# GpSimd list scatters: carry instructions put behind pacing waits, carry numbering recounted, and the per-slot scatter schedule regrouped

A Trainium2 kernel in raw Bass, reviewed for correctness before it was run.

## The reference

~~~python
import numpy as np
import jax
import jax.numpy as jnp
def _softmax(x, axis=-1):
    return jax.nn.softmax(x, axis=axis)
def _gelu(x):
    return jax.nn.gelu(x, approximate=True)
def _silu(x):
    return jax.nn.silu(x)
def _sigmoid(x):
    return jax.nn.sigmoid(x)
def _layernorm(x, axis=-1, eps=1e-05):
    m = jnp.mean(x, axis=axis, keepdims=True)
    v = jnp.var(x, axis=axis, keepdims=True)
    return (x - m) / jnp.sqrt(v + eps)
def _scatter_add(tgt, idx, src, axis=0):
    return tgt.at[idx].add(src)
def _segment_sum(src, seg, n):
    return jax.ops.segment_sum(src, seg, n)
kernel_name = 'mk_flamingo_gated_d1_seqx_r2_0bf9e9'
def setup_inputs(seed: int=0):
    np.random.seed(seed)
    _w = jnp.asarray
    def _rec_inputs():
        import jax
        import jax.numpy as jnp
        _rk = jax.random.key(seed)
        x = 7.22e-05 + 1 * jax.random.normal(jax.random.fold_in(_rk, 1), (16, 256, 1024), jnp.float32)
        _lenS = 256 - jax.random.randint(jax.random.fold_in(_rk, 7), (16,), 0, max(1, 256 // 4) + 1, jnp.int32)
        _lenS2 = 256 - jax.random.randint(jax.random.fold_in(_rk, 8), (16,), 0, max(1, 256 // 4) + 1, jnp.int32)
        _ctx_512P = jax.random.normal(jax.random.fold_in(_rk, 11), (16, 16, 256), jnp.float32)
        _ctx_512c = jax.random.dirichlet(jax.random.fold_in(_rk, 511), 0.3 * jnp.ones((16,), jnp.float32), (16, 256))
        _ctx_512t = jnp.einsum('bsk,bkd->bsd', _ctx_512c, _ctx_512P)
        _ctx_512t = _ctx_512t * jax.lax.rsqrt(jnp.mean(jnp.square(_ctx_512t)) + 1e-12) * 0.953939
        ctx_512 = -0.000514642 + 1.00011 * (_ctx_512t + 0.3 * jax.random.normal(jax.random.fold_in(_rk, 611), (16, 256, 256), jnp.float32))
        _g = jax.random.normal(jax.random.fold_in(_rk, 9001), (2, 1), jnp.float32)
        _g = jnp.sign(_g) * jnp.maximum(jnp.abs(_g), 1.0) + (_g == 0) * 1.0
        g_xattn = _g[0]
        g_ffn = _g[1]
        return (x, ctx_512, g_xattn, g_ffn)
    x, ctx_512, g_xattn, g_ffn = _rec_inputs()
    def _L0_xattn_setup():
        import jax, jax.numpy as jnp
        import numpy as np
        B, S, E = (2, 1024, 1024)
        QH, KVH = (32, 8)
        D = E // QH
        G = QH // KVH
        DROPOUT = 1.0
        key = jax.random.key(seed)
        k1, k2, k3 = jax.random.split(key, 3)
        q = jax.random.normal(k1, (B, S, E), dtype=jnp.float32)
        k = jax.random.normal(k2, (B, S, E // G), dtype=jnp.float32)
        v = jax.random.normal(k3, (B, S, E // G), dtype=jnp.float32)
        return {'q': q, 'k': k, 'v': v}
    _L0_xattn_all = _L0_xattn_setup()
    _L0_xattn_in = {k: v for k, v in _L0_xattn_all.items() if k in ()}
    del _L0_xattn_all
    def _L0_ffn_setup():
        import jax, jax.numpy as jnp
        import numpy as np
        B, S, H = (2, 512, 1024)
        I = 512
        E = 32
        Z = 32
        K = 8
        SCALE = 1.5
        CAP = 512
        EPS = 1e-20
        def _moe_forward(x, w_cls, bias, w_gate_up, w_down):
            T = x.shape[0] * x.shape[1]
            xf = x.reshape(T, H)
            logits = xf.astype(jnp.float32) @ w_cls.T
            scores = jax.nn.softmax(logits, axis=-1)
            _, topk_idx = jax.lax.top_k(scores + bias[None, :], K)
            w = jnp.take_along_axis(scores, topk_idx, axis=-1)
            w = w / (w.sum(-1, keepdims=True) + EPS) * SCALE
            routed = topk_idx < E
            w_r = jnp.where(routed, w, 0.0)
            w_z = jnp.where(routed, 0.0, w)
            N = T * K
            flat_ids = jnp.where(routed, topk_idx, E).reshape(-1)
            x_exp = jnp.repeat(xf, K, axis=0)
            order = jnp.argsort(flat_ids)
            ids_s = flat_ids[order]
            counts = jax.ops.segment_sum(jnp.ones(N, jnp.int32), flat_ids, num_segments=E + 1)
            starts = jnp.cumsum(counts) - counts
            pos = jnp.arange(N) - starts[ids_s]
            buf = jnp.zeros((E, CAP, H), xf.dtype).at[ids_s, pos].set(x_exp[order], mode='drop')
            gu = jnp.einsum('ech,ehf->ecf', buf, w_gate_up)
            g, u = jnp.split(gu, 2, axis=-1)
            act = jax.nn.silu(g) * u
            y = jnp.einsum('eci,eih->ech', act, w_down)
            valid = (ids_s < E) & (pos < CAP)
            y_tok = jnp.where(valid[:, None], y[jnp.clip(ids_s, 0, E - 1), jnp.clip(pos, 0, CAP - 1)], 0.0)
            y_exp = jnp.zeros((N, H), xf.dtype).at[order].set(y_tok).reshape(T, K, H)
            routed_out = jnp.einsum('tk,tkh->th', w_r, y_exp)
            out = routed_out * (1.0 + w_z.sum(-1, keepdims=True))
            return out.reshape(x.shape)
        key = jax.random.key(seed)
        ks = jax.random.split(key, 5)
        x = jax.random.normal(ks[0], (B, S, H), jnp.float32)
        w_cls = jax.random.normal(ks[1], (E + Z, H), jnp.float32) / np.float32(np.sqrt(H))
        bias = jax.random.normal(ks[2], (E + Z,), jnp.float32) * 0.02
        w_gate_up = jax.random.normal(ks[3], (E, H, 2 * I), jnp.float32) * 0.02
        w_down = jax.random.normal(ks[4], (E, I, H), jnp.float32) * 0.02
        return {'x': x, 'w_cls': w_cls, 'bias': bias, 'w_gate_up': w_gate_up, 'w_down': w_down}
    _L0_ffn_all = _L0_ffn_setup()
    _L0_ffn_in = {k: v for k, v in _L0_ffn_all.items() if k in ('w_cls', 'bias', 'w_gate_up', 'w_down')}
    del _L0_ffn_all
    return {'x': x, 'ctx_512': ctx_512, 'g_xattn': g_xattn, 'g_ffn': g_ffn, 'L0_ffn_w_cls': _L0_ffn_in['w_cls'], 'L0_ffn_bias': _L0_ffn_in['bias'], 'L0_ffn_w_gate_up': _L0_ffn_in['w_gate_up'], 'L0_ffn_w_down': _L0_ffn_in['w_down']}
def reference(x, ctx_512, g_xattn, g_ffn, L0_ffn_w_cls, L0_ffn_bias, L0_ffn_w_gate_up, L0_ffn_w_down):
    import jax
    import jax.numpy as jnp
    def _L0_xattn_ref(q, k, v):
        import jax, jax.numpy as jnp
        import numpy as np
        B, S, E = (2, 1024, 1024)
        QH, KVH = (32, 8)
        D = E // QH
        G = QH // KVH
        DROPOUT = 1.0
        b, s, _ = q.shape
        qh = q.reshape(b, s, KVH, G, D).transpose(0, 2, 3, 1, 4)
        kh = k.reshape(b, s, KVH, D).transpose(0, 2, 1, 3)
        vh = v.reshape(b, s, KVH, D).transpose(0, 2, 1, 3)
        scale = 1.0 / jnp.sqrt(jnp.float32(D))
        scores = jnp.einsum('bkgsd,bktd->bkgst', qh, kh) * scale
        attn = jax.nn.softmax(scores, axis=-1) / DROPOUT
        out = jnp.einsum('bkgst,bktd->bkgsd', attn, vh)
        return out.transpose(0, 3, 1, 2, 4).reshape(b, s, E)
    def _L0_ffn_ref(x, w_cls, bias, w_gate_up, w_down):
        import jax, jax.numpy as jnp
        import numpy as np
        B, S, H = (2, 512, 1024)
        I = 512
        E = 32
        Z = 32
        K = 8
        SCALE = 1.5
        CAP = 512
        EPS = 1e-20
        def _moe_forward(x, w_cls, bias, w_gate_up, w_down):
            T = x.shape[0] * x.shape[1]
            xf = x.reshape(T, H)
            logits = xf.astype(jnp.float32) @ w_cls.T
            scores = jax.nn.softmax(logits, axis=-1)
            _, topk_idx = jax.lax.top_k(scores + bias[None, :], K)
            w = jnp.take_along_axis(scores, topk_idx, axis=-1)
            w = w / (w.sum(-1, keepdims=True) + EPS) * SCALE
            routed = topk_idx < E
            w_r = jnp.where(routed, w, 0.0)
            w_z = jnp.where(routed, 0.0, w)
            N = T * K
            flat_ids = jnp.where(routed, topk_idx, E).reshape(-1)
            x_exp = jnp.repeat(xf, K, axis=0)
            order = jnp.argsort(flat_ids)
            ids_s = flat_ids[order]
            counts = jax.ops.segment_sum(jnp.ones(N, jnp.int32), flat_ids, num_segments=E + 1)
            starts = jnp.cumsum(counts) - counts
            pos = jnp.arange(N) - starts[ids_s]
            buf = jnp.zeros((E, CAP, H), xf.dtype).at[ids_s, pos].set(x_exp[order], mode='drop')
            gu = jnp.einsum('ech,ehf->ecf', buf, w_gate_up)
            g, u = jnp.split(gu, 2, axis=-1)
            act = jax.nn.silu(g) * u
            y = jnp.einsum('eci,eih->ech', act, w_down)
            valid = (ids_s < E) & (pos < CAP)
            y_tok = jnp.where(valid[:, None], y[jnp.clip(ids_s, 0, E - 1), jnp.clip(pos, 0, CAP - 1)], 0.0)
            y_exp = jnp.zeros((N, H), xf.dtype).at[order].set(y_tok).reshape(T, K, H)
            routed_out = jnp.einsum('tk,tkh->th', w_r, y_exp)
            out = routed_out * (1.0 + w_z.sum(-1, keepdims=True))
            return out.reshape(x.shape)
        return _moe_forward(x, w_cls, bias, w_gate_up, w_down)
    x = x + jnp.tanh(g_xattn[0]) * _L0_xattn_ref(_layernorm(x, axis=-1), ctx_512, ctx_512)
    x = x + jnp.tanh(g_ffn[0]) * _L0_ffn_ref(_layernorm(x, axis=-1), L0_ffn_w_cls, L0_ffn_bias, L0_ffn_w_gate_up, L0_ffn_w_down)
    return x
_drawn_inputs = setup_inputs
def setup_inputs(seed=0):
    import zlib
    import numpy as np
    out = dict(_drawn_inputs(seed))
    spreads = {}
    factors = {}
    for name, (base, spread) in spreads.items():
        noise = np.random.default_rng([zlib.crc32(name.encode()), seed]).standard_normal(out[name].shape)
        drawn = base * np.exp(spread * noise) if base else spread * noise
        out[name] = jnp.asarray(drawn.astype(out[name].dtype))
    for name, factor in factors.items():
        out[name] = (out[name] * factor).astype(out[name].dtype)
    return out
~~~

## The kernel before

This version passed the check below.

Parts that the change does not touch are left out, as marked.

~~~python
from contextlib import ExitStack
import concourse.bass as bass
from concourse import mybir
F32 = mybir.dt.float32
F16 = mybir.dt.float16
I32 = mybir.dt.int32
U32 = mybir.dt.uint32
ALU = mybir.AluOpType
ACT = mybir.ActivationFunctionType
AXX = mybir.AxisListType.X
P = 128
D = 32
G = 4
KV = 8
NH = G * KV
S = 256
T2 = S // P
H = NH * D
KB = H // P
NROUTED = 32
NALL = 64
TOPK = 8
CAP = 512
CT = CAP // P
FF = 512
FB = FF // P
ROUTE_SCALE = 1.5
LN_EPS = 1e-5
ROUTE_EPS = 1e-20
XS_SCALE = 64.0
C_SCALE = 16.0
W_SCALE = 256.0
A_SCALE = 32.0
M_SCALE = 32768.0
VW = 2 * D
NO_SLOT = float(1 << 20)
FILLS = ["K0", "Q0", "X1", "Q1", "M1", "X2", "Q2", "X3", "K1", "Q3", "L", "Q4", "Q5", "M0", "Q6", "C", "Q7", "X0"]
CHUNKS = FB + 2
HALF = 1024
BLOCK_ORDER = (1, 2, 3, 0)
Y_BANK = (4, 0, 2, 4)
FREE = 2
Y_FREE = 8
class Tally:
    def __init__(self, engine, sem, base=0):
        self.engine, self.sem, self.base, self.n = engine, sem, base, 0
    def add(self, instruction):
        instruction.then_inc(self.sem, 1)
        self.n += 1
        return self.base + self.n
    def wait(self, value=None):
        self.engine.wait_ge(self.sem, self.base + self.n if value is None else value)
    def close(self, steps):
        assert self.n == steps, (self.n, steps)
def gated_block_kernel(nc, x, ctx_512, g_xattn, g_ffn, w_cls, bias, w_gate_up, w_down, out, nb=16, ne=NROUTED):
    ntok = nb * S
    x_v = x.rearrange("b (t p) h -> b p t h", p=P)
    c_v = ctx_512.rearrange("b (t p) h -> b p t h", p=P)
# ... lines 59 to 62 left out
    pairs = nc.dram_tensor("pairs", [ntok, 2 * H], F16).ap()
    lists = nc.dram_tensor("lists", [NROUTED * CAP, 2], I32).ap()
# ... lines 65 to 67 left out
    with ExitStack() as whole:
        stack = [whole]
        def sb(name, shape, dt=F32):
            return stack[-1].enter_context(nc.sbuf_tensor(name, shape, dt))
        def sem(name):
            return whole.enter_context(nc.semaphore(name))
        psum = whole.enter_context(nc.psum_tensor("psum", [P, 8, 512], F32))
# ... lines 75 to 81 left out
        qs = sb("qs", [98, 2, NH, S], F16)
        ks = sb("ks", [98, 2, KV, S], F16)
        prob = sb("prob", [P, 8, G * S])
        xr = sb("xr", [P, T2, H])
        xn = sb("xn", [P, T2, H])
        cx = sb("cx", [P, T2, KV, D])
        kd = sb("kd", [P, T2, KV, 96], F16)
        vf = sb("vf", [P, 2, T2, KV, VW])
        ot = sb("ot", [P, 2, G // 2, S])
        mx = sb("mx", [P, T2, NH])
# ... lines 92 to 114 left out
        slot0 = sb("slot0", [P, NROUTED])
        token = sb("token", [P, T2, TOPK])
        lg = sb("lg", [P, T2, NALL])
        lmax = sb("lmax", [P, T2])
# ... lines 119 to 123 left out
        biased = sb("biased", [P, T2, NALL])
        top = sb("top", [P, T2, TOPK])
        topi = sb("topi", [P, T2, TOPK], U32)
        topf = sb("topf", [P, T2, TOPK])
        left = sb("left", [P, T2, NALL])
        mask = sb("mask", [P, T2, NALL], F16)
# ... lines 130 to 137 left out
        carry = sb("carry", [P, NROUTED])
        hot = sb("hot", [P, T2, TOPK, NROUTED])
        pick = sb("pick", [P, 2, T2, TOPK, NROUTED])
        picked = sb("picked", [P, 2, T2 * TOPK])
        dest = sb("dest", [P, 2, T2 * TOPK], I32)
        entry = sb("entry", [P, 2, T2 * TOPK, 2], I32)
        wcraw = at[0:NALL, 0].rearrange("p h d -> p (h d)")
        wcpair = prob[0:NALL, 0, :].bitcast(F16).rearrange("p (u h) -> p u h", u=2)
# ... lines 146 to 163 left out
        X_BANK = (5, 7)
# ... lines 165 to 202 left out
        t_full, t_free = sem("t_full"), sem("t_free")
        v_full, v_free = sem("v_full"), sem("v_free")
        o_full, o_free = sem("o_full"), sem("o_free")
        x2_ready = sem("x2_ready")
# ... lines 207 to 219 left out
        def on(b, lag):
            return not isinstance(b, int) or 0 <= b + lag < nb
        def at_step(b, n):
            return isinstance(b, int) and b == n
        def fills_of(step):
            lag = {"K": 1, "Q": 1, "M": 1, "X": -2, "L": -2, "C": -2}
            return [f for f in FILLS if on(step, {"M1": 0, "X0": -1}.get(f, lag[f[0]]))]
        def nth_fill(step, name):
            if isinstance(step, int):
                return sum(len(fills_of(i)) for i in range(-2, step)) + fills_of(step).index(name) + 1
            return nth_fill(2, name) + len(FILLS) * (step - 2)
        def of_p(b, name):
            return nth_fill(b - 1, name)
        def of_r(b, name):
            return nth_fill(b + 1 if name == "X0" else b + 2, name)
        def fill_m(b, hf):
            return nth_fill(b, "M1") if hf else of_p(b, "M0")
        def x_bank(name, b):
            n = nth_fill(b, name) if isinstance(b, int) else nth_fill(2, name)
            return n % 2
        def before(name, b):
            if isinstance(b, int):
                return (nth_fill(b, name) - 1) // 2
            return (nth_fill(2, name) - 1) // 2 + len(FILLS) // 2 * (b - 2)
        def step_p(b, name):
            return b if name == "M1" else b - 1
        def step_r(b, name):
            return b + 1 if name == "X0" else b + 2
        def nth_norm1(b):
            return 2 * b - 2 + (max(0, 3 - b) if isinstance(b, int) else 0)
        def nth_norm2(b):
            return 2 * b + 5 - (max(0, b + 4 - nb) if isinstance(b, int) else 0)
        def loops(eng, step, hinted=None, lead=3):
            for b in range(-2, lead):
                step(b, b % 2)
            trips = (nb - 3 - lead) // 2
            with (nc.Fori(0, trips, engines=[hinted], hint_back_edge=True) if hinted else eng.Fori(0, trips)) as i:
                step(2 * i + lead, 1)
                step(2 * i + lead + 1, 0)
            for b in range(nb - 3, nb + 3):
                step(b, b % 2)
        def early(b):
            return isinstance(b, int) and b >= nb
        def is_first(b):
            return isinstance(b, int) and b == 0
        def loops2(eng, step):
            step(0, 0, False)
# ... lines 267 to 276 left out
        def _(sp):
# ... lines 278 to 289 left out
            def load_v(b, par):
                if not (isinstance(b, int) and b < 2):
                    sp.wait_ge(v_full, 8 * (b - 1))
                for t in range(T2):
                    sp.dma_start(vf[:, par, t, :, 0:D],
# ... lines 295 to 312 left out
            def step(b, par):
# ... lines 314 to 325 left out
                if on(b, -1):
                    store_pairs(b - 1)
                if at_step(b, nb - 1):
                    sp.wait_ge(x_full, of_p(nb - 1, "Q7"))
                    for i in range(4):
                        weights(0, i)
                if at_step(b, nb):
                    sp.wait_ge(t_full, 32 * nb)
                    for i in range(4, CHUNKS):
                        weights(0, i)
            def weights(e, i):
                if not is_first(e):
                    if i < FB:
                        sp.wait_ge(wgu_lo, 2 * FB * (e - 1) + 2 * (i + 1))
                    else:
                        sp.wait_ge(wdn_lo, 2 * (e - 1) + i - FB + 1)
                if i < FB:
                    for h in range(2):
                        sp.dma_start(wraw[:, i, h * HALF:(h + 1) * HALF].rearrange("p (k f) -> p k f", k=KB),
                                     gu_v[e][:, :, h, i * P:(i + 1) * P]).then_inc(w_in[i], 16)
                else:
                    for h in range(2):
                        sp.dma_start(wraw[:, i, h * 1024:(h + 1) * 1024].rearrange("p (k f) -> p k f", k=FB // 2),
                                     dn_v[e][:, 2 * h:2 * h + 2, (i - FB) * 512:(i - FB + 1) * 512]).then_inc(w_in[i], 16)
            def get_slots(e, par):
                if not (isinstance(e, int) and e < 2):
                    sp.wait_ge(added, 16 * CT * (e - 1))
                sp.dma_start(slots[:, par], lists_v[e]).then_inc(slots_in[par], 16)
            loops(sp, step)
            for half_out in lists_out:
                sp.wait_ge(half_out, 8 * T2 * TOPK * nb)
            sp.wait_ge(stage1, 4)
            sp.wait_ge(x2_out, 16 * nb)
            sp.wait_ge(pairs_out, 16 * nb)
            def get_gslots(e, par):
                if isinstance(e, int) and e == 2:
                    first_wait(sp)
                elif not (isinstance(e, int) and e < 2):
                    sp.wait_ge(gathered, 16 * CT * (e - 2))
                sp.dma_start(gslots[:, par], lists_v[e]).then_inc(gslots_in[par], 16)
            get_gslots(0, 0)
            get_gslots(1, 1)
            get_slots(0, 0)
            def step2(e, par, last):
                if is_first(e):
                    first_wait(sp)
                if not last:
                    for i in (0, 1):
                        weights(e + 1, i)
                if not isinstance(e, int) or e + 2 < ne:
                    get_gslots(e + 2, par)
                if not last:
                    get_slots(e + 1, 1 - par)
                    for i in (2, FB, 3, FB + 1):
                        weights(e + 1, i)
            loops2(sp, step2)
            sp.wait_ge(added, 16 * CT * ne)
        @block.gpsimd
        def _(pool):
            def const(ins):
                ins.then_inc(pool_order, 1)
                pool_n[0] += 1
                pool.wait_ge(pool_order, pool_n[0])
            pool_n = [0]
            const(pool.iota(empty[:], pattern=[[0, NROUTED * CT], [0, 2]], base=int(NO_SLOT), channel_multiplier=0))
            pool.memset(ident[:], 0.0).then_inc(consts, 1)
            pool.wait_ge(consts, 1)
            const(pool.affine_select(out=ident[:], in_=ident[:], compare_op=ALU.not_equal, fill=1.0, base=0,
                                     pattern=[[-1, P]], channel_multiplier=1))
            const(pool.memset(ones[:], 1.0))
            const(pool.memset(identf[:], 0.0))
            const(pool.affine_select(out=identf[:], in_=identf[:], compare_op=ALU.not_equal, fill=1.0, base=0,
                                     pattern=[[-1, P]], channel_multiplier=1))
            const(pool.memset(vf[:, :, :, :, D:], 1.0))
            const(pool.affine_select(out=tri[:], in_=ones[:], compare_op=ALU.is_gt, fill=0.0, base=0,
                                     pattern=[[1, P]], channel_multiplier=-1))
            const(pool.iota(iota_e[:], pattern=[[1, NROUTED]], base=0, channel_multiplier=0,
                            allow_small_or_imprecise_dtypes=True))
            const(pool.iota(slot0[:], pattern=[[CAP, NROUTED]], base=-int(NO_SLOT), channel_multiplier=0,
                            allow_small_or_imprecise_dtypes=True))
            const(pool.iota(token[:], pattern=[[P, T2], [0, TOPK]], base=0, channel_multiplier=1,
                            allow_small_or_imprecise_dtypes=True))
            const(pool.memset(half[:], -0.5))
            const(pool.memset(spare[:, 3:4], 0.0))
            const(pool.memset(carry[:], 0.0))
            const(pool.memset(ks[96:98, :, :, :], M_SCALE))
            pool.memset(half[:], -0.5).then_inc(consts, 1)
            pool.wait_ge(consts, 2)
            n0 = pool_n[0]
            def carry_wait(n):
                pool.wait_ge(pool_order, n0 + n)
                pool.tensor_tensor(spare[:, 2:3], spare[:, 3:4], spare[:, 3:4], ALU.mult).then_inc(pool_order, 1)
            def power(which, n):
                pool.wait_ge(var_ready, n)
                pool.tensor_tensor(rstd[:, which], veps[:, which], half[:], ALU.pow).then_inc(rstd_ready, 1)
            def norm1(b):
                power(0, nth_norm1(b))
            def norm2(b):
                power(1, nth_norm2(b))
            def low_q(b, par, t):
                pool.wait_ge(qhi_ready, 4 * b + 2 * t + 2)
                pool.wait_ge(xn_ready, b + 1)
                pool.tensor_tensor(qd[:, par, t, :, 2, :], xn[:, t].rearrange("p (h d) -> p h d", d=D),
                                   qd[:, par, t, :, 0, :], ALU.subtract).then_inc(qlo_ready, 1)
            def scatter(b, par, n0, n1):
                if n0 == 0:
                    if is_first(b):
                        pool.wait_ge(lists_set, 16)
                    pool.wait_ge(entry_ready, b + 1)
                    carry_wait(b)
                for n in range(n0, min(n1, T2 * TOPK)):
                    pool.indirect_dma_start(
                        out=lists, out_offset=bass.IndirectOffsetOnAxis(ap=dest[:, par, n:n + 1].bitcast(U32), axis=0),
                        in_=entry[:, par, n, :], in_offset=None, bounds_check=NROUTED * CAP - 1,
                        oob_is_err=False).then_inc(lists_out[par], 16)
            def step(b, par):
                for kv in range(KV):
                    if kv == 0 and on(b, 2):
                        norm1(b + 2)
                    if not early(b) and on(b, -3) and (kv >= 3 or on(b, -4)):
                        pool.wait_ge(v_full, 8 * b + kv - 2)
                    if kv < 3 and on(b, -4) and not early(b):
                        scatter(b - 4, par, 10 + 2 * kv, 12 + 2 * kv)
                    if kv == 2 and at_step(b, nb):
                        scatter(b - 3, 1 - par, 0, 10)
                    if kv == 3 and on(b, -1):
                        norm2(b - 1)
                    if kv in (2, 3) and on(b, 2):
                        low_q(b + 2, par, kv - 2)
                    if kv == 3 and at_step(b, nb):
                        scatter(b - 3, 1 - par, 10, T2 * TOPK)
                    elif kv >= 3 and on(b, -3) and (at_step(b, nb - 1) or early(b)) and not at_step(b, nb):
                        scatter(b - 3, 1 - par, 3 * kv - 9, 3 * kv - 6 if kv < KV - 1 else T2 * TOPK)
                    elif kv >= 3 and on(b, -3) and not early(b):
                        scatter(b - 3, 1 - par, 2 * kv - 6, 2 * kv - 4)
            loops(pool, step, lead=5)
            for half_out in lists_out:
                pool.wait_ge(half_out, 8 * T2 * TOPK * nb)
            pool.memset(slots[:], 0).then_inc(stage1, 1)
            pool.wait_ge(stage1, 4)
            pool.wait_ge(pairs_out, 16 * nb)
            pool.wait_ge(x2_out, 16 * nb)
            pool.wait_ge(xg_clear, 1)
            n0 += nb
            def gather(e, par):
                pool.wait_ge(gslots_in[par], 8 * e + 16 if par == 0 else 8 * (e + 1))
                if not is_first(e):
                    pool.wait_ge(gt_full, 8 * e)
                carry_wait(e if isinstance(e, int) and e < 2 else (CT + 1) * (e - 2) + 2)
                for c in range(CT):
                    pool.indirect_dma_start(
                        out=xg[:, c].rearrange("p a h -> p (a h)"), out_offset=None, in_=pairs,
                        in_offset=bass.IndirectOffsetOnAxis(ap=gslots[:, par, c, 0:1].bitcast(U32), axis=0),
                        bounds_check=ntok - 1, oob_is_err=False).then_inc(first_in[c] if is_first(e) else gathered, 16)
            def add(e, par, last):
                pool.wait_ge(slots_in[par], 8 * e + 16 if par == 0 else 8 * (e + 1))
                if not is_first(e):
                    pool.wait_ge(added, 16 * CT * e)
                for i, c in enumerate(BLOCK_ORDER):
                    pool.wait_ge(y_free, 8 * e + 2 * (i + 1) + Y_FREE)
                    carry_wait((CT + 1) * e + i + 3 - (max(0, e + 3 - ne) if isinstance(e, int) else 0))
                    pool.indirect_dma_start(
                        out=o_rows, out_offset=bass.IndirectOffsetOnAxis(ap=slots[:, par, c, 0:1].bitcast(U32), axis=0),
                        in_=ys[:, c, :], in_offset=None, bounds_check=ntok - 1, oob_is_err=False,
                        compute_op=ALU.add).then_inc(added, 16)
            def step2(e, par, last):
                if not isinstance(e, int) or e + 2 < ne:
                    gather(e + 2, par)
                add(e, par, last)
            gather(0, 0)
            gather(1, 1)
            loops2(pool, step2)
            pool.wait_ge(added, 16 * CT * ne)
        @block.scalar
        def _(act):
            act.wait_ge(small_in, 64)
            act.activation(tgate[:], gates[:], ACT.Tanh).then_inc(setup_act, 1)
            act.activation(wcpair[:, 0, :], wcraw, ACT.Copy, scale=W_SCALE).then_inc(setup_act, 1)
            act.wait_ge(consts, 2)
            def hi_q(b, par, t):
                if t == 0:
                    act.wait_ge(nmr_ready, nth_norm1(b))
                    if not (isinstance(b, int) and b < 2):
                        act.wait_ge(x_full, of_p(b - 2, "Q7"))
                for c in range(2):
                    act.activation(qd[:, par, t, :, c, :], x1[:, t].rearrange("p (h d) -> p h d", d=D), ACT.Identity,
                                   scale=rstd[:, 0, t:t + 1], bias=nmr[:, 0, t:t + 1]).then_inc(qhi_ready, 1)
            def hi_k(b):
                act.wait_ge(cx_in, 16 * (b + 1))
                if not is_first(b):
                    act.wait_ge(x_full, of_p(b - 1, "K1"))
                for c in (0, 2):
                    act.activation(kd[:, :, :, c * D:(c + 1) * D], cx[:], ACT.Copy, scale=C_SCALE).then_inc(khi_ready, 1)
            def hi_x(b, t):
                if t == 0:
                    act.wait_ge(nmr_ready, nth_norm2(b))
                    if not is_first(b):
                        act.wait_ge(x_full, of_r(b - 1, "X3"))
                        act.wait_ge(pairs_out, 16 * b)
                    act.wait_ge(qlo_ready, 2 * min(b + 4, nb) if isinstance(b, int) else 2 * (b + 4))
                for to in (xs[:, t, 0, :], xn[:, t]):
                    act.activation(to, x2[:, t], ACT.Identity, scale=rstd[:, 1, t:t + 1],
                                   bias=nmr[:, 1, t:t + 1]).then_inc(xhi_ready, 1)
            def k_stack(b, par, u):
                act.wait_ge(x_full, of_p(b, f"K{u}"))
                x = x_bank(f"K{u}", b - 1)
                act.activation(ks[0:96, par, 4 * u:4 * u + 4, :].rearrange("p k s -> p (k s)"), ps_x16[x][0:96, :],
                               ACT.Copy).then_inc(x_free[x], 1)
            def q_stack(b, par, kv):
# ... lines 535 to 554 left out
            def exps(b, kv, tt):
                u = (2 * kv + tt) % 8
                if tt == 0 and not (is_first(b) and kv < 4):
                    act.wait_ge(v_full, 8 * b + kv - 3)
                for pr in range(2):
                    act.wait_ge(t_full, 32 * b + 4 * kv + 2 * tt + pr + 1)
                    act.activation(prob[:, u, 512 * pr:512 * pr + 512], ps_t[:, pr], ACT.Exp,
                                   scale=1.0 / (XS_SCALE * C_SCALE * float(D) ** 0.5)).then_inc(t_free, 1)
            def take_heads(b, kv):
                n = 8 * b + kv
                act.wait_ge(v_full, n + 1)
                if not (isinstance(n, int) and n < 2):
                    act.wait_ge(o_full, n - 1)
                act.activation(ot[:, kv % 2], ps_v, ACT.Copy).then_inc(v_free, 1)
            def gu_hi(e, j, h):
                n = FB * e + j
                act.wait_ge(w_in[j], 32 * (e + 1))
                if not (isinstance(n, int) and n < 2):
                    act.wait_ge(gu_full, 2 * (n - 2) + h + 1)
                act.activation(wgu[:, j % 2, h, 0], wraw[:, j, h * HALF:(h + 1) * HALF], ACT.Copy,
# ... lines 575 to 580 left out
            def step(b, par):
                for kv in range(KV):
                    if on(b, 0):
                        exps(b, kv, 0)
# ... lines 585 to 594 left out
                    if kv < 2 and on(b, -1):
                        take_heads(b - 1, kv + KV - 2)
                    if kv >= 2 and on(b, 0):
                        take_heads(b, kv - 2)
# ... lines 599 to 610 left out
                    if kv == 3 and on(b, 2):
                        hi_k(b + 2)
                    if kv >= 4 and at_step(b, nb + 2):
                        gu_hi(0, (kv - 4) // 2, kv % 2)
            loops(act, step)
            act.wait_ge(lexp_ready, 2 * nb)
            act.activation(tgate[:, 0:1], tgate[:, 1:2], ACT.Copy).then_inc(stage1, 1)
            act.wait_ge(stage1, 4)
# ... lines 619 to 637 left out
            def step2(e, par, last):
                for j in range(FB):
                    silu(e, j)
                    for h in range(2):
                        if h == 1:
                            act_hi(e, j)
                        if j < 2:
                            gu_hi(e, j + 2, h)
                        elif not last:
                            gu_hi(e + 1, j - 2, h)
                    if j < 2:
                        dn_hi(e, j)
                act.wait_ge(slots_in[par], 8 * e + 16 if par == 0 else 8 * (e + 1))
                for i in range(CT):
                    for n2 in range(2):
# ... lines 653 to 655 left out
        def _(dve):
# ... lines 657 to 669 left out
            dve.wait_ge(setup_dve, 5)
            def carry_wait(tally):
                tally.add(dve.memset(spare[:, 0:1], 0.0))
            def norm_stats(src, which, tally):
# ... lines 674 to 676 left out
                tally.wait()
                carry_wait(tally)
                for t in range(T2):
                    tally.add(dve.bn_aggr(mv[:, which, t], stats[:, which, t]))
# ... lines 681 to 744 left out
            def bc(ap, shape):
                return ap.to_broadcast(shape)
            def router_a(b, tally):
                x = x_bank("L", step_r(b, "L"))
# ... lines 749 to 754 left out
            def router_b(b, tally):
# ... lines 756 to 759 left out
                link(dve.tensor_tensor(biased[:], score[:], bc(bias_b[:].unsqueeze(1), [P, T2, NALL]), ALU.add), tally)
                carry_wait(tally)
                for t in range(T2):
                    tally.add(dve.max(top[:, t], biased[:, t]))
                tally.wait()
                carry_wait(tally)
                for t in range(T2):
                    tally.add(dve.max_index(topi[:, t], top[:, t], biased[:, t]))
# ... lines 768 to 771 left out
            def router_w(b, tally):
# ... lines 773 to 777 left out
                tally.add(dve.tensor_tensor(hot[:].rearrange("p t k e -> p (t k) e"),
                                            bc(iota_e[:].unsqueeze(1), [P, T2 * TOPK, NROUTED]),
                                            bc(topf[:].rearrange("p t k -> p (t k)").unsqueeze(2), [P, T2 * TOPK, NROUTED]),
                                            ALU.is_equal))
                tally.wait()
# ... lines 783 to 795 left out
            def entries_a(b, tally):
# ... lines 797 to 800 left out
                for w, src in ((0, place), (1, coef)):
                    for t in range(T2):
                        tally.add(dve.tensor_tensor(pick[:, w, t], hot[:, t], bc(src[:, t].unsqueeze(1), [P, TOPK, NROUTED]), ALU.mult))
            def entries_b(b, par, tally):
                tally.wait()
                link(dve.tensor_reduce(picked[:], pick[:].rearrange("p w t k e -> p w (t k) e"), AXX, ALU.add), tally)
                if not (isinstance(b, int) and b < 2):
                    dve.wait_ge(lists_out[par], 8 * T2 * TOPK * (b - par))
                tally.add(dve.tensor_scalar(dest[:, par], picked[:, 0], NO_SLOT, None, ALU.add))
                tally.add(dve.tensor_copy(entry[:, par, :, 1].bitcast(F32), picked[:, 1]))
# ... lines 811 to 814 left out
            def own(b):
                return (N_A * on(b, 2) + N_PAIRS * (on(b, 0) + on(b, 1)) + N_OUT * (3 * on(b, -1) + 5 * on(b, 0))
                        + N_R1 * on(b, -1) + N_R2 * on(b, -2) + N_R3 * on(b, -3))
            def orders(b):
                if isinstance(b, int):
                    return sum(own(i) for i in range(-2, b))
                return orders(3) + own(3) * (b - 3)
            def gu_lo(e, j, h):
                dve.wait_ge(wgu_hi, 2 * FB * e + 2 * j + h + 1)
# ... lines 824 to 829 left out
            def step(b, par):
                tally = Tally(dve, dve_order, orders(b))
                def scored(kv, t):
                    if kv == 0 and on(b, 0):
                        maxima(b, KV - 1, t)
                    if kv > 0 and on(b, 1):
                        maxima(b + 1, kv - 1, t)
                for kv in range(KV):
                    scored(kv, 0)
                    if kv == 0 and on(b, 2):
                        stats_q(b + 2, tally)
                    if kv == 1 and on(b, 2):
                        apply_q(b + 2, tally)
                    if kv == (0 if early(b) else 1) and on(b, -3):
                        entries_a(b - 3, tally)
                    if kv == 3 and on(b, -1):
# ... lines 846 to 851 left out
                    if kv < 3 and on(b, -1):
                        heads_out(b - 1, kv + KV - 3, tally)
                    if kv >= 3 and on(b, 0):
                        heads_out(b, kv - 3, tally)
                    if kv == 0 and on(b, 0):
                        max_pairs(b, 1, tally)
                    if kv == (0 if early(b) else 2) and on(b, -3):
                        entries_b(b - 3, 1 - par, tally)
                    if kv == 2 and on(b, -1):
# ... lines 861 to 873 left out
                    if kv == 7 and on(b, -2):
                        router_w(b - 2, tally)
                    if kv >= 4 and at_step(b, nb + 2):
                        gu_lo(0, (kv - 4) // 2, kv % 2)
                    if kv == 0 and at_step(b, nb + 1):
                        dve.wait_ge(v_full, 8 * nb)
                        dve.memset(xg[:], 0.0).then_inc(xg_clear, 1)
                tally.close(own(b))
            loops(dve, step, mybir.EngineType.DVE)
            dve.wait_ge(x_free[x_bank("C", nb + 1)], before("C", nb + 1) + 1)
            dve.tensor_copy(filled[:], carry[0:1, :]).then_inc(filled_set, 1)
            dve.memset(spare[:, 4:5], 0.0).then_inc(stage1, 1)
# ... lines 886 to 893 left out
            def gate_up(e, j):
                n = FB * e + j
                dve.wait_ge(gu_full, 2 * n + 2)
                dve.wait_ge(sg_ready, n + 1)
                if not (isinstance(n, int) and n < 2):
                    dve.wait_ge(alo_ready, n - 1)
                dve.scalar_tensor_tensor(out=a32[:, j % 2], in0=ps_gu[:, j % 2, 1],
# ... lines 901 to 906 left out
            def step2(e, par, last):
                for j in range(FB):
                    gate_up(e, j)
                    for h in range(2):
                        if h == 1:
                            act_lo(e, j)
                        if j < 2:
                            gu_lo(e, j + 2, h)
                        elif not last:
                            gu_lo(e + 1, j - 2, h)
                    if j < 2:
# ... lines 918 to 925 left out
        def _(pe):
# ... lines 927 to 936 left out
            def take_bank(name, b):
                n = before(name, b)
                if not (isinstance(n, int) and n == 0):
                    pe.wait_ge(x_free[x_bank(name, b)], n)
                return ps_x16[x_bank(name, b)]
            def k_transpose(b, u):
                pe.wait_ge(kd_ready, b + 1)
# ... lines 944 to 963 left out
            def scores(b, par, kv, t):
                if t == 0:
                    pe.wait_ge(x_free[x_bank(f"Q{kv}", b - 1)], before(f"Q{kv}", b - 1) + 1)
                for pr in range(2):
                    n = 32 * b + 4 * kv + 2 * t + pr
                    if not (isinstance(n, int) and n < 2):
                        pe.wait_ge(s_free, n - 1)
                    for i in range(2):
# ... lines 972 to 975 left out
            def scores_t(b, par, kv, tt):
                if kv % 4 == 0 and tt == 0:
                    pe.wait_ge(mrow_in[kv // 4], 32 * (b + 1))
                for pr in range(2):
                    n = 32 * b + 4 * kv + 2 * tt + pr
                    if not (isinstance(n, int) and n < 2):
                        pe.wait_ge(t_free, n - 1)
                    h = G * kv + 2 * pr
                    pe.matmul(ps_t[:, pr], ks[0:98, par, kv, tt * P:(tt + 1) * P], qs[0:98, par, h:h + 2, :],
                              start=True, stop=True).then_inc(t_full, 1)
            def values(b, par, kv, u):
                if u == 0:
# ... lines 988 to 990 left out
                    n = 8 * b + kv
                    if not (isinstance(n, int) and n == 0):
                        pe.wait_ge(v_free, n)
                for tt in range(2):
# ... lines 995 to 998 left out
                if u == 1:
                    mm.then_inc(v_full, 1)
            def o_transpose(b, kv):
                n = 8 * b + kv
                pe.wait_ge(v_free, n + 1)
                if not (isinstance(n, int) and n == 0):
                    pe.wait_ge(o_free, n)
                for t in range(T2):
# ... lines 1007 to 1040 left out
            def step(b, par):
                def scored(kv, t):
                    if kv == 0 and on(b, 0):
                        scores(b, par, KV - 1, t)
                    if kv > 0 and on(b, 1):
                        scores(b + 1, 1 - par, kv - 1, t)
                def valued(kv, u):
                    if kv < 2 and on(b, -1):
                        values(b - 1, 1 - par, kv + KV - 2, u)
                    if kv >= 2 and on(b, 0):
                        values(b, par, kv - 2, u)
                for kv in range(KV):
                    if on(b, 0):
                        scores_t(b, par, kv, 0)
# ... lines 1055 to 1065 left out
                    if kv < 3 and on(b, -1):
                        o_transpose(b - 1, kv + KV - 3)
                    if kv >= 3 and on(b, 0):
                        o_transpose(b, kv - 3)
# ... lines 1070 to 1082 left out
            loops(pe, step, mybir.EngineType.PE)
            pe.wait_ge(x_free[x_bank("C", nb + 1)], before("C", nb + 1) + 1)
            pe.transpose(ps_x16[1][0:32, 0:P], ident[:, 0:32], ident[:]).then_inc(stage1, 1)
            def t_rows(e, u, skipped=0):
                c, part = u // 2, u % 2
                if is_first(e):
                    pe.wait_ge(first_in[c], 16)
                elif u == 0:
                    pe.wait_ge(gathered, 16 * CT * e)
                pe.wait_ge(gt_free, 8 * e + u - 1 + FREE)
# ... lines 1093 to 1095 left out
            TERMS = ((0, 0), (0, 1), (1, 0))
# ... lines 1097 to 1108 left out
            def down_part(c, n2, k):
                i = BLOCK_ORDER.index(c)
                w = wdn[:, n2].rearrange("p a (k h) -> p a k h", k=FB)
                for a, o in ((0, 0), (1, 0), (0, 1)):
                    mm = pe.matmul(psum[:, Y_BANK[i] + n2, :], apair[:, o, k, c * P:(c + 1) * P], w[:, a, k, :],
                                   start=(k == 0 and (a, o) == (0, 0)), stop=(k == FB - 1 and o == 1))
                return mm
            def down(e, c, skipped):
                i = BLOCK_ORDER.index(c)
# ... lines 1118 to 1121 left out
                for ks in (range(FB - 1), range(FB - 1, FB)):
                    for n2 in range(2):
                        if FB - 1 in ks:
                            pe.wait_ge(alo_ready, FB * e + FB)
                        elif i == 0:
                            pe.wait_ge(y_free, 8 * e + n2 - 1 + Y_FREE)
                        for k in ks:
# ... lines 1129 to 1131 left out
            def products(e, nt):
# ... lines 1133 to 1135 left out
                for c in range(1, nt):
                    down(e, c, CT - nt if c == nt - 1 else 0)
                if nt == 1:
                    pe.wait_ge(y_free, 8 * e + Y_FREE)
# ... lines 1140 to 1152 left out
            def opening(e, nt):
                if e is None or not is_first(e):
                    pe.wait_ge(y_free, 8 * ((ne if e is None else e) - 1) + 2 + Y_FREE)
                    for k in range(FB):
                        mm = down_part(0, 1, k)
                        if k == 0 and e is not None and nt <= 2:
                            mm.then_inc(gt_full, 4)
                        if k + 4 < 2 * nt:
                            t_rows(e, k + 4, CT - nt if k + 5 == 2 * nt else 0)
                    mm.then_inc(y_full, 1)
                else:
                    pe.wait_ge(stage1, 4)
                    for u in range(2 * nt):
                        t_rows(e, u, CT - nt if u + 1 == 2 * nt else 0)
            def body(e, nt):
                opening(e, nt)
# ... lines 1169 to 1188 left out
_INS = ['x', 'ctx_512', 'g_xattn', 'g_ffn', 'L0_ffn_w_cls', 'L0_ffn_bias', 'L0_ffn_w_gate_up', 'L0_ffn_w_down']
_OUTS = [((16, 256, 1024), 'float32')]
def kernel(**inputs):
# ... lines 1192 to 1197 left out
    for name in _INS:
        a = _np.ascontiguousarray(inputs[name])
        arrays[f"in_{name}_dram"] = a
        args.append(nc.dram_tensor(f"in_{name}_dram", a.shape, _mybir.dt.from_np(a.dtype), kind="ExternalInput").ap())
    for i, (shape, dtype) in enumerate(_OUTS):
        dt = _mybir.dt.from_np(_np.dtype(dtype))
        args.append(nc.dram_tensor(f"out_{i}_dram", shape, dt, kind="ExternalOutput").ap())
    gated_block_kernel(nc, *args)
    r = _run(nc, [arrays], core_ids=[0])
    return r.results[0]["out_0_dram"]
~~~

## The change

The GpSimd stream spreads each block's sixteen list scatters over the slots of a step, paced by the PE's `v_full` count. The change puts a small GpSimd instruction behind every pacing wait through a new helper `paced`, so the scatters that follow it are held by a carried wait. The new `carries(b)` gives the number of carry instructions before step `b`, so every `pool_order` wait still names an exact count. The branches that choose two or three scatters per slot are folded into one branch that paces first and then picks the schedule.

~~~diff
--- before.py
+++ after.py
@@ -426,14 +426,21 @@
                 pool.wait_ge(qhi_ready, 4 * b + 2 * t + 2)
                 pool.wait_ge(xn_ready, b + 1)
                 pool.tensor_tensor(qd[:, par, t, :, 2, :], xn[:, t].rearrange("p (h d) -> p h d", d=D),
                                    qd[:, par, t, :, 0, :], ALU.subtract).then_inc(qlo_ready, 1)
+            def carries(b):
+                if isinstance(b, int):
+                    return sum(on(i, -3) + (4 * on(i, -3) + 3 * on(i, -4)) * (not early(i)) for i in range(-2, b))
+                return carries(5) + 8 * (b - 5)
+            def paced(b, kv, n):
+                pool.wait_ge(v_full, 8 * b + kv - 2)
+                carry_wait(carries(b) + n)
             def scatter(b, par, n0, n1):
                 if n0 == 0:
                     if is_first(b):
                         pool.wait_ge(lists_set, 16)
                     pool.wait_ge(entry_ready, b + 1)
-                    carry_wait(b)
+                    carry_wait(carries(b + 3) + 3 * (on(b, -1) and not early(b + 3 if isinstance(b, int) else b)))
                 for n in range(n0, min(n1, T2 * TOPK)):
                     pool.indirect_dma_start(
                         out=lists, out_offset=bass.IndirectOffsetOnAxis(ap=dest[:, par, n:n + 1].bitcast(U32), axis=0),
                         in_=entry[:, par, n, :], in_offset=None, bounds_check=NROUTED * CAP - 1,
@@ -441,11 +448,10 @@
             def step(b, par):
                 for kv in range(KV):
                     if kv == 0 and on(b, 2):
                         norm1(b + 2)
-                    if not early(b) and on(b, -3) and (kv >= 3 or on(b, -4)):
-                        pool.wait_ge(v_full, 8 * b + kv - 2)
                     if kv < 3 and on(b, -4) and not early(b):
+                        paced(b, kv, kv)
                         scatter(b - 4, par, 10 + 2 * kv, 12 + 2 * kv)
                     if kv == 2 and at_step(b, nb):
                         scatter(b - 3, 1 - par, 0, 10)
                     if kv == 3 and on(b, -1):
@@ -453,21 +459,24 @@
                     if kv in (2, 3) and on(b, 2):
                         low_q(b + 2, par, kv - 2)
                     if kv == 3 and at_step(b, nb):
                         scatter(b - 3, 1 - par, 10, T2 * TOPK)
-                    elif kv >= 3 and on(b, -3) and (at_step(b, nb - 1) or early(b)) and not at_step(b, nb):
-                        scatter(b - 3, 1 - par, 3 * kv - 9, 3 * kv - 6 if kv < KV - 1 else T2 * TOPK)
-                    elif kv >= 3 and on(b, -3) and not early(b):
-                        scatter(b - 3, 1 - par, 2 * kv - 6, 2 * kv - 4)
+                    elif kv >= 3 and on(b, -3):
+                        if kv > 3 and not early(b):
+                            paced(b, kv, kv if on(b, -4) else kv - 3)
+                        if at_step(b, nb - 1) or early(b):
+                            scatter(b - 3, 1 - par, 3 * kv - 9, 3 * kv - 6 if kv < KV - 1 else T2 * TOPK)
+                        else:
+                            scatter(b - 3, 1 - par, 2 * kv - 6, 2 * kv - 4)
             loops(pool, step, lead=5)
             for half_out in lists_out:
                 pool.wait_ge(half_out, 8 * T2 * TOPK * nb)
             pool.memset(slots[:], 0).then_inc(stage1, 1)
             pool.wait_ge(stage1, 4)
             pool.wait_ge(pairs_out, 16 * nb)
             pool.wait_ge(x2_out, 16 * nb)
             pool.wait_ge(xg_clear, 1)
-            n0 += nb
+            n0 += carries(nb + 3)
             def gather(e, par):
                 pool.wait_ge(gslots_in[par], 8 * e + 16 if par == 0 else 8 * (e + 1))
                 if not is_first(e):
                     pool.wait_ge(gt_full, 8 * e)
~~~

## The check

The check is the build for the chip, then a run in the instruction-level simulator with its race detector on. The run must end, and the outputs must be finite and agree with the reference within bounds. The ways it can end:

A. it passes
B. a data race: two accesses to the same memory (SBUF, PSUM or DRAM) that nothing orders, a PSUM bank conflict among them
C. a semaphore race: a wait that different increments can meet, or an increment or clear that is not ordered with a wait and can change what the wait sees
D. deadlock or hang: instructions wait on each other for ever, whether the build finds the cycle, the simulator stops, or the run times out
E. NaN or inf turns up in an output or on the way
F. wrong values: finite, but they differ from the reference by more than the check allows
G. a read of memory that was never written or still holds another tile's data, or an access out of bounds
H. the build refuses the kernel: no space, an operand or instruction that the hardware rules do not allow, or a check of the builder such as low-precision accumulation
I. the chip stops the program with an error

## The review, before the run

**`pool_order`: increments against waits (nb = 16).** Only GpSimd increments it.
- Step 3 makes one carry in `scatter` at kv 3 (argument `carries(3)+0`) and four in `paced` (`kv - 3` = 1..4). That is 5, and `carries(4)` = 5.
- Step 4 makes 0, 1, 2, then 3 in `scatter`, then 4..7, so `carries(5)` = 13.
- The loop runs 4 trips over steps 5..12 at 8 carries each. Both the closed form and the sum give `carries(13)` = 77.
- Steps 13..15 add 8 each, giving 101. Steps 16, 17 and 18 add one each, giving 104.
- `n0 += carries(nb + 3)` adds that 104, so the gather and add numbering starts correctly.
- At step 16 the `scatter` carry uses `carries(16) + 0`, because `early(16)` kills the 3. Safe.

**Dropped `v_full` wait at kv 3.** It only set the pace. `norm2` waits for `var_ready`, `low_q` for `qhi_ready` and `xn_ready`, and the scatter for `entry_ready`. Safe.

**`spare[:, 2:3]`.** Each carry waits for the previous one. Safe.

**Scatter coverage per block.**
- Ordinary steps issue n = 0..9 at kv 3..7. The next step issues 10..15 at kv 0..2.
- Step 15 issues 0..15 in threes, with four in the last slot. Steps 17 and 18 do the same.
- Step 16 is special: kv 2 issues `scatter(b - 3, 1 - par, 0, 10)` and kv 3 issues `scatter(b - 3, 1 - par, 10, T2 * TOPK)`. Block 13 is then complete.

**Step 16, kv 4..7, deserves the least trust.** The old branch ended in `and not at_step(b, nb)`, and the other old branch needed `not early(b)`, so nothing was issued there. The new branch is `elif kv >= 3 and on(b, -3)`. The preceding `if` catches only kv 3, and `on(16, -3)` is true (13 < 16).

`early(16)` skips `paced` but selects `scatter(b - 3, 1 - par, 3 * kv - 9, ...)`. This issues block 13 again: n = 3..5, 6..8, 9..11 and 12..15, which is 13 repeated DMAs.

**Consequences.**
1. DRAM `lists`: each repeated scatter writes the same in-bounds rows as its first copy. Between the two, GpSimd waits only for `var_ready` in `norm2(15)`, never for `lists_out`. Per the Trainium skill (DMA: Bandwidth & Descriptors), two DMAs on one queue are not ordered until a completion semaphore is waited for. This is an unordered write against a write.
2. `lists_out[1]`: block 13 now adds 29 × 16 = 464 instead of 256. For block 15 the DVE waits for `8 * T2 * TOPK * (b - par)` = 128 × 14 = 1792. By then 6 × 256 + 464 = 2000 has been issued, so 208 surplus increments can meet the wait.
3. `dest[:, 1]` and `entry[:, 1]`: the DVE rewrites them for block 15 in `entries_b` after that wait. The repeated DMAs still read them as offsets and source, and the wait no longer proves they have finished.
4. The closing waits for 8 × 16 × 16 = 2048 face a total of 2256, so they can pass before block 15's last scatters land. SP's first `gslots` load could then read `lists` early.

**What shows first.** The repeated write to `lists` comes in step 16. The ambiguous DVE wait comes at step 18. If indirect writes are tracked by row, the data race is first. If DMAs of one queue counted as ordered, the semaphore race would be first.

**Other classes.** Every wait is reachable, since the counts only overshoot, so no hang follows. The repeated data are normally identical, so values would probably survive. Shapes, dtypes and buffer sizes are unchanged. The symbolic `carries(b)` is linear in the loop variable, like the existing waits.

A 6%, B 54%, C 33%, D 2%, E 0%, F 2%, G 1%, H 1%, I 1%

Forecast: B

## The result

The version failed with a data race.

~~~text
RaceCondition: Single-core race (core 0)
WRITE(lists) without proper synchronization with prior op WRITE(lists) that updates lists_out1 to 1600, but this WRITE only waited on lists_out1 >= 1536. Both are SDMA packets (numbered per (queue, engine) ring, over the whole run, in the order their producers registered them): prior is packet #211 on SWDGE queue 0 (qPoolDynamic) engine 0; current is packet #224 on SWDGE queue 0 (qPoolDynamic) engine 0: same ring (engine 0), but no packet from #211 up to (not including) #224 carries DMB or WB, and a bit on the later packet itself orders nothing before it. Remedy: DMB or WB on the earlier packe [cut]
Prior Instruction I-1363 :  PL DMACopy out=[dt.int32@lists_set:[[2, 16384], [1, 2]]] in=[dt.int32@entry_set+38:[[64, 128], [1, 2]], dt.uint32@dest_set+19:[[32, 128], [1, 1]], R[Pool_val_16383_1361]] queue=qPoolDynamic mode=Copy oob_is_err=False cce_op=AluOpType.bypass single_packet=False ant_dge_precooked=False  update:S[lists_out1]+=16
Current Instruction I-1404 :  PL DMACopy out=[dt.int32@lists_set:[[2, 16384], [1, 2]]] in=[dt.int32@entry_set+38:[[64, 128], [1, 2]], dt.uint32@dest_set+19:[[32, 128], [1, 1]], R[Pool_val_16383_1402]] queue=qPoolDynamic mode=Copy oob_is_err=False cce_op=AluOpType.bypass single_packet=False ant_dge_precooked=False  update:S[lists_out1]+=16
~~~

## The repair

A later version passed the same check. Against the failing version:

~~~diff
--- before.py
+++ after.py
@@ -454,19 +454,19 @@
                         scatter(b - 4, par, 10 + 2 * kv, 12 + 2 * kv)
                     if kv == 2 and at_step(b, nb):
                         scatter(b - 3, 1 - par, 0, 10)
                     if kv == 3 and on(b, -1):
                         norm2(b - 1)
                     if kv in (2, 3) and on(b, 2):
                         low_q(b + 2, par, kv - 2)
                     if kv == 3 and at_step(b, nb):
                         scatter(b - 3, 1 - par, 10, T2 * TOPK)
-                    elif kv >= 3 and on(b, -3):
+                    elif kv >= 3 and on(b, -3) and not at_step(b, nb):
                         if kv > 3 and not early(b):
                             paced(b, kv, kv if on(b, -4) else kv - 3)
                         if at_step(b, nb - 1) or early(b):
                             scatter(b - 3, 1 - par, 3 * kv - 9, 3 * kv - 6 if kv < KV - 1 else T2 * TOPK)
                         else:
                             scatter(b - 3, 1 - par, 2 * kv - 6, 2 * kv - 4)
             loops(pool, step, lead=5)
             for half_out in lists_out:
                 pool.wait_ge(half_out, 8 * T2 * TOPK * nb)
~~~

## Why

The fault is in the regrouped branch of GpSimd's `step`. The version before issued nothing in step 16 (nb = 16) for kv 4 to 7. One old branch ended in `and not at_step(b, nb)`, and the other required `not early(b)`. The change replaced both with `elif kv >= 3 and on(b, -3):`. The `if` in front of it catches only kv 3, and `on(16, -3)` is true because 13 < 16.

In step 16, `par` is 0, so these scatters use half 1. The order for block 13 is then:

- kv 2: `scatter(b - 3, 1 - par, 0, 10)` issues n = 0 to 9.
- kv 3: `scatter(b - 3, 1 - par, 10, T2 * TOPK)` issues n = 10 to 15, which completes the block.
- kv 4: `early(16)` skips `paced` and selects `scatter(b - 3, 1 - par, 3 * kv - 9, ...)`. This issues n = 3, 4 and 5 a second time.

The message matches this count in four places.

- **Operands.** Each half of `dest` holds 16 words and each half of `entry` holds 32. `dest_set+19` is 16 + 3 and `entry_set+38` is 32 + 6. Both instructions are therefore half 1, n = 3.
- **Prior value.** Blocks 1, 3, 5, 7, 9 and 11 add 6 × 256 = 1536 to `lists_out[1]`. Block 13's n = 0 to 3 add 64 more, which gives 1600.
- **Packets.** From the first n = 3 to its repeat there are thirteen scatters, n = 3 to 15, and #211 + 13 = #224. Thirteen earlier blocks of 16 are 208 scatters, so counting from zero the first n = 3 is number 211.
- **Waited value.** Before writing block 13's entries, the DVE waits for `8 * T2 * TOPK * (b - par)` = 128 × 12 = 1536. GpSimd inherits that through `entry_ready`. Between the two copies it waits only for `var_ready` in `norm2(15)`.

So the repeat writes the same rows of `lists` while the first write is not known to have landed. Adjacent scatters of different n are equally unordered, yet the earlier version passed with them. The report comes at the first repeated index, which fits a checker that compares the rows actually written.

The repair is the one line `elif kv >= 3 and on(b, -3) and not at_step(b, nb):`. It restores the exclusion, so all thirteen repeated DMAs disappear. That cures the fault. It also brings `lists_out[1]` back from 2256 to the 2048 that the closing wait expects.

The rest of the change is unaltered in the version that passed: `carries`, `paced`, the dropped kv 3 wait on `v_full`, and `n0 += carries(nb + 3)`. None of it caused the failure. The repeats start at n = 3 or later, so they never reach the carry under `if n0 == 0:`, and the carry count was right in both versions.

The run stopped at the first report. It does not show whether the surplus increments would have been reported later as a semaphore race.

## On a chip

Possibly: the repeated writes alone carry the same bytes, but 208 surplus increments on `lists_out[1]` could let the DVE rewrite `dest` and `entry` for block 15 while earlier scatters may still read them, and could let the closing waits pass before the last list rows land. The Trainium skill (DMA: Bandwidth & Descriptors) says DMAs on one queue are not ordered and that the full completion count is the guarantee; the surplus follows from the code. Whether the timing would ever expose it is not shown.

## The review in hindsight

The review was right in letter and in place. The deciding step was taking the merged branch at the one special step: "The preceding `if` catches only kv 3, and `on(16, -3)` is true (13 < 16)." It then listed the repeats, 3..5 first. The tool reported exactly n = 3.

It also closed the carry numbering with numbers, and the repaired version, which keeps that numbering, passed. The dropped `v_full` wait at kv 3, which it called safe, stayed dropped in that version too.

It kept 33% on the semaphore race. Its own account put the repeated write in step 16 and the ambiguous wait in step 18. It named two doubts: whether indirect writes are tracked by row, and whether DMAs of one queue count as ordered. On the second, the skill rule it cited says that on the chip they are not ordered until a completion semaphore is waited for, which favoured the data race. How the checker treats either was not settled by the code as printed.

## What to carry to other kernels

When branches of a software-pipelined schedule are merged, write out the special steps (first, last, drain) and list which slots issue work before and after. A dropped exclusion can issue the same DMAs twice with no wait between them. Then total the completion increments per semaphore against the waits: repeated DMAs both write the same rows unordered and inflate the count that later waits rely on. Two DMAs on one queue that write the same rows are not ordered by the queue, so a repeat needs something that proves the first copy has landed, such as a wait. Where several DMAs in flight share a semaphore, check that the count waited for cannot be reached by increments of the others.
